# A change to a kernel

A Trainium2 kernel in Tile for eight cores. Each change is traced through the code before it is run; then its result is given, and at the end why.

## The inputs

From the reference program:

~~~python
kernel_name = 'mk_sandwich_d1_jaxref_r4_623ace'
~~~

The reference program's inputs, by name, type and shape, before any split over the cores:

~~~text
L0_attn_x: bfloat16 [2, 2048, 256]
L0_attn_ln1_g: bfloat16 [256]
L0_attn_ln1_b: bfloat16 [256]
L0_attn_ln2_g: bfloat16 [256]
L0_attn_ln2_b: bfloat16 [256]
L0_attn_time_decay: bfloat16 [256]
L0_attn_time_first: bfloat16 [256]
L0_attn_time_mix_k: bfloat16 [256]
L0_attn_time_mix_v: bfloat16 [256]
L0_attn_time_mix_r: bfloat16 [256]
L0_attn_att_Wk: bfloat16 [256, 256]
L0_attn_att_Wv: bfloat16 [256, 256]
L0_attn_att_Wr: bfloat16 [256, 256]
L0_attn_att_Wo: bfloat16 [256, 256]
L0_attn_cm_k: bfloat16 [256]
L0_attn_cm_r: bfloat16 [256]
L0_attn_ffn_Wk: bfloat16 [1024, 256]
L0_attn_ffn_Wr: bfloat16 [256, 256]
L0_attn_ffn_Wv: bfloat16 [256, 1024]
L0_ffn_ln1_g: bfloat16 [256]
L0_ffn_ln1_b: bfloat16 [256]
L0_ffn_ln2_g: bfloat16 [256]
L0_ffn_ln2_b: bfloat16 [256]
L0_ffn_Wq: bfloat16 [256, 256]
L0_ffn_Wk: bfloat16 [256, 256]
L0_ffn_Wv: bfloat16 [256, 256]
L0_ffn_Wo: bfloat16 [256, 256]
L0_ffn_Wg: bfloat16 [256, 8]
L0_ffn_W1: bfloat16 [8, 256, 1024]
L0_ffn_b1: bfloat16 [8, 1024]
L0_ffn_W2: bfloat16 [8, 1024, 256]
L0_ffn_b2: bfloat16 [8, 256]
~~~

## The kernel

This version passes the check below. Parts that the changes do not touch are left out, as marked.

~~~python
import contextlib
import numpy as np
from concourse import bass, mybir
F = mybir.dt.float32
HB = mybir.dt.bfloat16
FH = mybir.dt.float16
AF = mybir.ActivationFunctionType
ALU = mybir.AluOpType
AX = mybir.AxisListType
PSUM = bass.MemoryType.PSUM
EPS = 1e-5
GAMMA = 3.4
L_LO, L_HI = 1e-25, 1e30
NEG = -1e38
def input_shard_spec():
    return {}
def _tables():
    tab = np.zeros((8, 26), np.float32)
    for pid in range(8):
        b, r = divmod(pid, 4)
        for R in range(8):
            rb, rr = divmod(R, 4)
# ... lines 23 to 29 left out
def kernel(tc, ins, outs):
    nc = tc.nc
    out = outs[0]
    A = lambda n: ins["L0_attn_" + n]
    B = lambda n: ins["L0_ffn_" + n]
    ALL = [list(range(8))]
    V, S, G, T, SY = nc.vector, nc.scalar, nc.gpsimd, nc.tensor, nc.sync
    pid = SY.partition_id()
    S.preload_act_table_set("natural_log_exp_and_others")
    c_tab = nc.inline_tensor(_tables(), name="c_tab")
    eye = np.eye(128, dtype=np.float32)
    c_eyeh = nc.inline_tensor(eye.astype(np.float16), name="c_eyeh")
    c_iota = nc.inline_tensor(np.arange(513, dtype=np.float32)[None], name="c_iota")
    ind8 = np.zeros((128, 8), np.float32)
    ind8[np.arange(128), np.arange(128) // 16] = 1.0
    c_ind8 = nc.inline_tensor(ind8, name="c_ind8")
    ind2 = np.zeros((128, 128), np.float32)
    ind2[32 * (np.arange(128) // 32) + 16, np.arange(128)] = 1.0
    c_ind2 = nc.inline_tensor(ind2, name="c_ind2")
    c_perm = nc.inline_tensor(np.array([[0, 1], [1, 0]], np.float16), name="c_perm")
    with tc.tile_pool(name="cp", bufs=1) as cp, contextlib.ExitStack() as _stk:
        xf = A("x")[:, :, :].rearrange("b t c -> (b t) c")
        xo = cp.tile([128, 4, 256], HB, name="xo")
        xh = cp.tile([2, 256], HB, name="xh")
        SY.dma_start(out=xo[:], in_=xf[bass.ds(pid * 512, 512), :].rearrange("(n p) c -> p n c", p=128))
        ph = (pid * 512 + 4095) & 4095
        ph2 = (pid * 512 + 4094) & 4095
        SY.dma_start(out=xh[0:1, :], in_=xf[bass.ds(ph, 1), :])
        SY.dma_start(out=xh[1:2, :], in_=xf[bass.ds(ph2, 1), :])
        tab = cp.tile([128, 26], F, name="tab")
        SY.dma_start(out=tab[:], in_=c_tab[bass.ds(pid, 1), :].to_broadcast([128, 26]))
        identh = cp.tile([128, 128], FH, name="identh")
        S.dma_start(out=identh[:], in_=c_eyeh[:, :])
        identb = cp.tile([128, 128], HB, name="identb")
        V.tensor_copy(identb[:], identh[:])
        prow = cp.tile([15, 256], HB, name="prow")
        names = [A("ln1_g"), A("ln1_b"), A("time_mix_k"), A("time_mix_v"), A("time_mix_r"), A("time_decay"),
                 A("time_first"), A("ln2_g"), A("ln2_b"), A("cm_k"), A("cm_r"), B("ln1_g"), B("ln1_b"),
                 B("ln2_g"), B("ln2_b")]
        for i, n in enumerate(names):
            (S, G)[i % 2].dma_start(out=prow[i:i + 1, :], in_=n[:].unsqueeze(0))
        perm = cp.tile([2, 2], FH, name="perm")
        S.dma_start(out=perm[:], in_=c_perm[:, :])
        def wload(name, src, eng, rows):
            t = cp.tile([128, rows // 128, src.shape[1]], HB, name=name)
            eng.dma_start(out=t[:], in_=src[:, :].rearrange("(n p) c -> p n c", p=128))
            return t
        wk_r = wload("wk_r", A("att_Wk"), S, 256)
        wv_r = wload("wv_r", A("att_Wv"), S, 256)
        wr_r = wload("wr_r", A("att_Wr"), S, 256)
        wo_r = wload("wo_r", A("att_Wo"), G, 256)
        fk_r = wload("fk_r", A("ffn_Wk"), G, 1024)
        fr_r = wload("fr_r", A("ffn_Wr"), G, 256)
        fv_r = wload("fv_r", A("ffn_Wv"), G, 256)
        iota = cp.tile([128, 513], F, name="iota")
        S.dma_start(out=iota[:], in_=c_iota[:, :].to_broadcast([128, 513]))
        ind8t = cp.tile([128, 8], F, name="ind8t")
        S.dma_start(out=ind8t[:], in_=c_ind8[:, :])
        ind2t = cp.tile([128, 128], F, name="ind2t")
        S.dma_start(out=ind2t[:], in_=c_ind2[:, :])
        wq = wload("wq", B("Wq"), G, 256)
        wk = wload("wk", B("Wk"), G, 256)
        wv = wload("wv", B("Wv"), G, 256)
        wo = wload("wo", B("Wo"), G, 256)
        wg = wload("wg", B("Wg"), G, 256)
        b1r = cp.tile([64, 128], HB, name="b1r")
        G.dma_start(out=b1r[:], in_=B("b1")[:, :].rearrange("e (n f) -> (e n) f", f=128))
        b2t = cp.tile([8, 256], HB, name="b2t")
        G.dma_start(out=b2t[:], in_=B("b2")[:, :])
        y = cp.tile([128, 4, 256], F, name="y")
        z0 = cp.tile([128, 4, 256], F, name="z0")
        hmask, hneg = tab[:, 24:25], tab[:, 25:26]
        def bn(pool, src, n, P=128, tag=""):
            mv = pool.tile([P, n, 2], F, name="mv" + tag)
            for i in range(n):
                st = pool.tile([P, 6], F, name="st" + tag, bufs=4)
                V.bn_stats(st[:], src(i))
                V.bn_aggr(mv[:, i, :], st[:])
            return mv
        def rstd(pool, mv, n, scale, bias, P=128, tag=""):
            r = pool.tile([P, n], F, name="rs" + tag)
            S.activation(r[:], mv[:, :, 1], AF.Ln, scale=scale, bias=bcol(bias)[:P, :])
            S.activation(r[:], r[:], AF.Exp, scale=-0.5)
            return r
        bc = {}
        def bcol(v):
            if v not in bc:
                t = cp.tile([128, 1], F, name="bc%d" % len(bc))
                V.memset(t[:], v)
                bc[v] = t
            return bc[v]
        E1 = EPS * EPS
        bcol(E1)
        bcol(EPS)
        bcol(1.0)
        bcol(1e-12)
        with tc.tile_pool(name="ap", bufs=1) as ap, tc.tile_pool(name="aps", bufs=1, space=PSUM) as pp:
            def tp():
                return pp.tile([128, 2, 512], FH, name="tp", bufs=2)
            def mm():
                return pp.tile([128, 512], F, name="mm", bufs=5)
            mvh = bn(ap, lambda i: xh[:, :], 1, P=2, tag="h")
            mv = bn(ap, lambda i: xo[:, i, :], 4, tag="a")
            s2h = rstd(ap, mvh, 1, 1 + EPS, E1, P=2, tag="h2")
            s2 = rstd(ap, mv, 4, 1 + EPS, E1, tag="a2")
            s1h = rstd(ap, mvh, 1, 1.0, EPS, P=2, tag="h1")
            s1 = rstd(ap, mv, 4, 1.0, EPS, tag="a1")
            zz = ap.tile([128, 4, 256], FH, name="zz")
            zh = ap.tile([2, 256], FH, name="zh")
# ... lines 139 to 141 left out
            x0 = ap.tile([128, 4, 256], F, name="x0")
            x0h = ap.tile([2, 256], F, name="x0h")
# ... lines 144 to 146 left out
            ptp = pp.tile([128, 2, 16], HB, name="sm", bufs=1)
            for ct in range(2):
                T.transpose(ptp[:, ct, 0:15], prow[:, ct * 128:(ct + 1) * 128], identb[:15, :15])
            pT = cp.tile([128, 2, 16], F, name="pT")
            V.tensor_copy(pT[:, :, 0:15], ptp[:, :, 0:15])
            par = lambda i, ct: pT[:, ct, i:i + 1]
            om = cp.tile([128, 2, 3], F, name="om")
            V.tensor_scalar(om[:], pT[:, :, 2:5], -1.0, 1.0, op0=ALU.mult, op1=ALU.add)
            wdec = cp.tile([128, 2], F, name="wdec")
            S.activation(wdec[:], pT[:, :, 5], AF.Exp)
            V.tensor_scalar(wdec[:], wdec[:], -1.0, None, op0=ALU.mult)
            def wT(dst_fn, src, nrow, ncol):
                for ct in range(ncol):
                    for r0 in range(0, nrow, 4):
                        n = min(4, nrow - r0)
                        t = pp.tile([128, 512], HB, name="tw", bufs=2, tag="tp")
                        for r in range(n):
                            T.transpose(t[:, r * 128:(r + 1) * 128], src[:, r0 + r, ct * 128:(ct + 1) * 128], identb[:])
                        dst_fn(ct, r0 * 128, n * 128, t)
            wcur = cp.tile([128, 3, 2, 256], FH, name="wcur")
            wprv = cp.tile([128, 3, 2, 256], FH, name="wprv")
            for j, wr_ in enumerate((wk_r, wv_r, wr_r)):
                def f(ct, o, n, t, j=j):
                    S.activation(wcur[:, j, ct, :], t[:, :256], AF.Copy, scale=par(2 + j, ct))
                    V.tensor_scalar(wprv[:, j, ct, :], t[:, :256], om[:, ct, j:j + 1], None, op0=ALU.mult)
                wT(f, wr_, 2, 2)
            xaT = ap.tile([128, 2, 514], FH, name="xaT")
            zt = tp()
            for ct in range(2):
                for i in range(4):
                    T.transpose(zt[:, ct, i * 128:(i + 1) * 128], zz[:, i, ct * 128:(ct + 1) * 128], identh[:])
            zth = pp.tile([128, 2, 2], FH, name="sm", bufs=1)
            for ct in range(2):
# ... lines 180 to 185 left out
            kS = ap.tile([128, 2, 513], F, name="kS")
            vS = ap.tile([128, 2, 513], F, name="vS")
            er = ap.tile([128, 2, 513], F, name="er")
            psh = pp.tile([128, 6], F, name="sm", bufs=1)
# ... lines 190 to 209 left out
            st = ap.tile([128, 3, 2, 513], F, name="st")
# ... lines 211 to 217 left out
            e1 = ap.tile([128, 2, 511], F, name="e1")
            e2 = ap.tile([128, 2, 511], F, name="e2")
            e2v = ap.tile([128, 2, 511], F, name="e2v")
# ... lines 221 to 231 left out
            sm = ap.tile([128, 3, 2], F, name="smr")
            V.tensor_copy(sm[:], st[:, :, :, 512])
            sall = ap.tile([128, 8, 3, 2], F, name="sall")
            with tc.collective(replica_groups=ALL, shared_outs=[sall[:]], sems=1) as cc:
                cc.remote_dma_broadcast_einops(sall[:].rearrange("p r s o -> p r (s o)"), sm[:].rearrange("p s o -> p (s o)"),
                                               remote_sem=cc.sems[0], repeat="R p f -> S p R f")
                cc.wait_inc(cc.sems[0], 16, acquire=[sall[:]])
            ku = ap.tile([128, 2, 513], F, name="ku")
            for ot in range(2):
                V.tensor_scalar(ku[:, ot, :], kS[:, ot, :], par(6, ot), None, op0=ALU.add)
            m1 = ap.tile([128, 2, 513], F, name="m1")
            V.tensor_max(m1[:], ku[:], ppx[:])
            S.activation(er[:], er[:], AF.Exp, scale=-1.0)
            cw = ap.tile([128, 2, 8], F, name="cw")
            for ot in range(2):
                V.scalar_tensor_tensor(cw[:, ot, :], tab[:, 0:8], wdec[:, ot:ot + 1], tab[:, 16:24], op0=ALU.mult, op1=ALU.add)
            woT = cp.tile([128, 2, 256], HB, name="woT")
            wT(lambda ct, o, n, t: S.copy(woT[:, ct, o:o + n], t[:, :n]), wo_r, 2, 2)
            fkT = cp.tile([128, 2, 1024], HB, name="fkT")
            wT(lambda ct, o, n, t: S.copy(fkT[:, ct, o:o + n], t[:, :n]), fk_r, 8, 2)
            frT = cp.tile([128, 2, 256], HB, name="frT")
            wT(lambda ct, o, n, t: S.copy(frT[:, ct, o:o + n], t[:, :n]), fr_r, 2, 2)
            fvT = cp.tile([128, 8, 256], HB, name="fvT")
            wT(lambda ct, o, n, t: S.copy(fvT[:, ct, o:o + n], t[:, :n]), fv_r, 2, 8)
            pall = ap.tile([128, 2, 8], F, name="pall")
            V.tensor_add(pall[:], cw[:], sall[:, :, 2, :].rearrange("p r o -> p o r"))
            pm = ap.tile([128, 2], F, name="pm")
            V.reduce_max(pm[:], pall[:], axis=AX.X)
            V.tensor_sub(pall[:], pall[:], pm[:].unsqueeze(2).to_broadcast([128, 2, 8]))
            S.activation(pall[:], pall[:], AF.Exp)
            ab = ap.tile([128, 2, 2], F, name="ab")
            V.tensor_mul(pall[:], pall[:], tab[:, 8:16].unsqueeze(1).to_broadcast([128, 2, 8]))
            for s_ in range(2):
                abx = ap.tile([128, 2, 8], F, name="abx", bufs=2)
                V.tensor_mul(abx[:], pall[:], sall[:, :, s_, :].rearrange("p r o -> p o r"))
                V.reduce_sum(ab[:, s_, :], abx[:], axis=AX.X)
            D = ap.tile([128, 2, 513], F, name="D")
            for ot in range(2):
                V.tensor_scalar(D[:, ot, :], iota[:], wdec[:, ot:ot + 1], pm[:, ot:ot + 1], op0=ALU.mult, op1=ALU.add)
            rw = ap.tile([128, 2, 513], FH, name="rw")
            X = ap.tile([128, 3, 2, 513], F, name="X")
            num = ap.tile([128, 2, 513], F, name="num")
            den = ap.tile([128, 2, 513], F, name="den")
# ... lines 275 to 292 left out
            x1 = ap.tile([128, 4, 256], F, name="x1")
            x1h = ap.tile([1, 256], F, name="x1h")
# ... lines 295 to 307 left out
            z2 = ap.tile([128, 4, 256], FH, name="zz")
            z2h = ap.tile([1, 256], FH, name="z2h")
# ... lines 310 to 312 left out
            xcT = ap.tile([128, 2, 513], FH, name="xcT")
            zt = tp()
            zth = pp.tile([128, 2, 2], FH, name="sm", bufs=1)
# ... lines 316 to 323 left out
            df = ap.tile([128, 2, 512], FH, name="df")
            xk2 = ap.tile([128, 2, 512], FH, name="xk2")
            xr2 = ap.tile([128, 2, 512], FH, name="xr2")
# ... lines 327 to 331 left out
            kk = ap.tile([128, 8, 512], HB, name="kk")
            for h in range(8):
# ... lines 334 to 336 left out
                rl = ap.tile([128, 512], FH, name="rl", bufs=3)
                S.activation(rl[:], ps[:], AF.Relu)
                V.tensor_mul(kk[:, h, :], rl[:], rl[:])
            sg = ap.tile([128, 4, 256], F, name="sg")
# ... lines 341 to 348 left out
            x2 = ap.tile([128, 4, 256], F, name="x2")
# ... lines 350 to 363 left out
            z4 = ap.tile([128, 4, 256], FH, name="zz")
# ... lines 365 to 368 left out
            wkg = ap.tile([128, 2, 256], FH, name="wkg")
# ... lines 370 to 375 left out
            zT = ap.tile([128, 2, 512], FH, name="zT")
            hT = ap.tile([128, 2, 512], FH, name="hT")
# ... lines 378 to 380 left out
            ks = ap.tile([128, 2, 512], FH, name="ks")
            qs = ap.tile([128, 2, 512], FH, name="qs")
            sqk = ap.tile([128, 2, 512], F, name="sqk")
            sqq = ap.tile([128, 2, 512], F, name="sqq")
            vs = ap.tile([128, 8, 4, 32], FH, name="vs")
# ... lines 386 to 403 left out
            nk = ap.tile([8, 2], F, name="nk")
            cs = ap.tile([8, 2, 512], F, name="cs")
            csh = ap.tile([8, 2, 512], FH, name="csh")
# ... lines 407 to 415 left out
            Kt = cp.tile([128, 8, 512], FH, name="Kt")
            Qt = cp.tile([128, 8, 512], FH, name="Qt")
            Vr = cp.tile([128, 8, 4, 32], FH, name="Vr")
            G.memset(Kt[:], -1.0)
            G.memset(Qt[:], 0.0)
            with tc.collective(replica_groups=ALL, shared_outs=[Kt[:], Qt[:], Vr[:]], sems=3) as cc:
# ... lines 422 to 428 left out
                for hl in range(2):
                    cc.remote_dma_broadcast_einops(Qt[32 * hl + 16:32 * hl + 17], csh[:, hl, :], remote_sem=cc.sems[1],
                                                   rearrange="R (S d) t -> S d R t", sizes=dict(d=1))
                cc.wait_inc(cc.sems[0], 32, acquire=[Kt[:]])
                cc.wait_inc(cc.sems[1], 64, acquire=[Qt[:]])
                cc.wait_inc(cc.sems[2], 16, acquire=[Vr[:]])
            SY.dma_start(out=Kt[64:128, 4:8, :], in_=Kt[0:64, 4:8, :])
            S.dma_start(out=Qt[64:128, 4:8, :], in_=Qt[0:64, 4:8, :])
        wp = _stk.enter_context(tc.tile_pool(name="wp", bufs=1))
        w1 = wp.tile([128, 8, 2, 1024], HB, name="w1")
        w2 = wp.tile([128, 8, 8, 256], HB, name="w2")
        for e in range(8):
            G.dma_start(out=w1[:, e], in_=B("W1")[e, :, :].rearrange("(n p) f -> p n f", p=128))
            G.dma_start(out=w2[:, e], in_=B("W2")[e, :, :].rearrange("(n p) d -> p n d", p=128))
        Va = wp.tile([128, 8, 4, 2, 32], FH, name="Va")
        V.memset(Va[:], 1.0)
        V.tensor_copy(Va[:, :, :, :, 0:16], Vr[:].rearrange("p r i (h d) -> p r i h d", h=2))
        ctx = wp.tile([64, 8, 512], FH, name="ctx")
        with tc.tile_pool(name="tp", bufs=1) as bp, tc.tile_pool(name="tps", bufs=1, space=PSUM) as pp:
            NB = 3
            for rd in range(4):
                qsl = slice(rd * 128, (rd + 1) * 128)
                acc = pp.tile([128, 512], F, name="acc", bufs=2)
                units = [(kt, b, hl) for kt in range(16) for b in range(2) for hl in range(2)]
                for g0 in range(0, 64, NB):
                    g = units[g0:g0 + NB]
                    sp = pp.tile([128, NB, 512], F, name="sp", bufs=2)
                    for i, (kt, b, hl) in enumerate(g):
                        j = 32 * (2 * b + hl)
                        T.matmul(sp[:, i, :], lhsT=Kt[j:j + 17, 4 * b + kt // 4, (kt % 4) * 128:(kt % 4 + 1) * 128],
                                 rhs=Qt[j:j + 17, 4 * b:4 * b + 4, qsl], start=True, stop=True)
                    pt = bp.tile([128, NB, 512], HB, name="pt", bufs=4)
                    S.activation(pt[:, :len(g), :], sp[:, :len(g), :], AF.Exp)
                    for i, (kt, b, hl) in enumerate(g):
                        j = 32 * (2 * b + hl)
                        T.matmul(acc[j:j + 32, :], lhsT=Va[:, 4 * b + kt // 4, kt % 4, hl, :], rhs=pt[:, i, :],
                                 start=kt == 0, stop=kt == 15)
                ac = bp.tile([128, 512], F, name="ac", bufs=2)
                V.tensor_copy(ac[:], acc[:])
                lb = pp.tile([128, 512], F, name="acc", bufs=2)
                T.matmul(lb[:], lhsT=ind2t[:], rhs=ac[:], start=True, stop=True)
                rc = bp.tile([128, 512], F, name="rc", bufs=2)
                V.reciprocal(rc[:], lb[:])
                for b in range(2):
                    V.tensor_mul(ctx[0:64, 4 * b:4 * b + 4, qsl],
                                 ac[64 * b:64 * b + 64, :].rearrange("p (r t) -> p r t", r=4),
                                 rc[64 * b:64 * b + 64, :].rearrange("p (r t) -> p r t", r=4))
        cT = wp.tile([128, 2, 512], FH, name="cT")
        with tc.collective(replica_groups=ALL, shared_outs=[cT[:]], sems=1) as cc:
            for hl in range(2):
                cc.remote_dma_broadcast_einops(cT[:, hl, :], ctx[32 * hl:32 * hl + 16], remote_sem=cc.sems[0],
                                               rearrange="R d S t -> S (R d) t")
            cc.wait_inc(cc.sems[0], 32, acquire=[cT[:]])
        with tc.tile_pool(name="ep", bufs=1) as ep, tc.tile_pool(name="eps", bufs=1, space=PSUM) as pp:
            def mm():
                return pp.tile([128, 512], F, name="mm", bufs=3)
            xb = ep.tile([128, 4, 256], F, name="xb")
            for i in range(4):
                ps = mm()
                for hl in range(2):
                    T.matmul(ps[:, :256], lhsT=cT[:, hl, i * 128:(i + 1) * 128], rhs=wo[:, hl, :], start=hl == 0, stop=hl == 1)
                V.tensor_add(xb[:, i, :], ps[:, :256], z0[:, i, :])
            mv5 = bn(ep, lambda i: xb[:, i, :], 4, tag="a")
            t6 = rstd(ep, mv5, 4, 1.0, EPS, tag="a1")
            z5 = ep.tile([128, 4, 256], FH, name="z5")
            for i in range(4):
                V.tensor_scalar(z5[:, i, :], xb[:, i, :], mv5[:, i, 0:1], t6[:, i:i + 1], op0=ALU.subtract, op1=ALU.mult)
            zt = pp.tile([128, 2, 512], FH, name="tp", bufs=1)
            for ct in range(2):
                for i in range(4):
                    T.transpose(zt[:, ct, i * 128:(i + 1) * 128], z5[:, i, ct * 128:(ct + 1) * 128], identh[:])
            xt = ep.tile([128, 2, 512], FH, name="xt")
            for ct in range(2):
                V.tensor_scalar(xt[:, ct, :], zt[:, ct, :], par(13, ct), par(14, ct), op0=ALU.mult, op1=ALU.add)
            lg = pp.tile([128, 4, 8], F, name="mm", bufs=3)
            for i in range(4):
                for ct in range(2):
                    T.matmul(lg[:, i, :], lhsT=xt[:, ct, i * 128:(i + 1) * 128], rhs=wg[:, ct, :], start=ct == 0, stop=ct == 1)
            lgs = ep.tile([128, 4, 8], F, name="lgs")
            V.tensor_copy(lgs[:], lg[:])
            srt = ep.tile([128, 4, 8], F, name="srt")
            wt = ep.tile([128, 4, 8], F, name="wt")
            for i in range(4):
                V.max(srt[:, i, :], lgs[:, i, :])
                V.tensor_scalar(wt[:, i, :], lgs[:, i, :], srt[:, i, 0:1], None, op0=ALU.subtract)
            S.activation(wt[:], wt[:], AF.Exp)
            ws = ep.tile([128, 4], F, name="ws")
            for i in range(4):
                V.scalar_tensor_tensor(wt[:, i, :], lgs[:, i, :], srt[:, i, 1:2], wt[:, i, :], op0=ALU.is_ge, op1=ALU.mult)
            V.reduce_sum(ws[:], wt[:], axis=AX.X)
            V.reciprocal(ws[:], ws[:])
            for i in range(4):
                V.tensor_scalar(wt[:, i, :], wt[:, i, :], ws[:, i:i + 1], None, op0=ALU.mult)
            wth = ep.tile([128, 4, 8], FH, name="wth")
            V.tensor_copy(wth[:], wt[:])
            wtT = pp.tile([8, 512], FH, name="tp", bufs=1)
            for i in range(4):
                T.transpose(wtT[:, i * 128:(i + 1) * 128], wth[:, i, :], identh[:])
            wts = ep.tile([8, 512], FH, name="wts")
            V.tensor_copy(wts[:], wtT[:])
            b1p = pp.tile([128, 64], HB, name="tp", bufs=1)
            T.transpose(b1p[:], b1r[:], identb[:64, :64])
            b1T = ep.tile([128, 64], F, name="b1T")
            V.tensor_copy(b1T[:], b1p[:])
            for i in range(4):
                ps = mm()
                T.matmul(ps[:, :256], lhsT=wts[:, i * 128:(i + 1) * 128], rhs=b2t[:], start=True, stop=True)
                V.tensor_add(xb[:, i, :], ps[:, :256], xb[:, i, :])
            for e in range(8):
                h1 = ep.tile([128, 8, 512], FH, name="h1", bufs=2)
                for f in range(8):
                    ps = mm()
                    for ct in range(2):
                        T.matmul(ps[:], lhsT=w1[:, e, ct, f * 128:(f + 1) * 128], rhs=xt[:, ct, :], start=ct == 0, stop=ct == 1)
                    S.activation(h1[:, f, :], ps[:], AF.Gelu_apprx_tanh, bias=b1T[:, e * 8 + f:e * 8 + f + 1])
                for i in range(4):
                    yp = pp.tile([128, 256], F, name="yp", bufs=4)
                    for f in range(8):
                        T.matmul(yp[:], lhsT=h1[:, f, i * 128:(i + 1) * 128], rhs=w2[:, e, f, :], start=f == 0, stop=f == 7)
                    V.scalar_tensor_tensor(xb[:, i, :], yp[:], wt[:, i, e:e + 1], xb[:, i, :], op0=ALU.mult, op1=ALU.add)
            S.preload_act_table_set("natural_log_exp_and_others")
            mv6 = bn(ep, lambda i: xb[:, i, :], 4, tag="a")
            t7 = rstd(ep, mv6, 4, 1.0, EPS, tag="a1")
            ob = ep.tile([128, 4, 256], HB, name="ob")
            oall = ep.tile([128, 8, 4 * 256], HB, name="oall")
            for i in range(4):
                V.tensor_scalar(xb[:, i, :], xb[:, i, :], mv6[:, i, 0:1], t7[:, i:i + 1], op0=ALU.subtract, op1=ALU.mult)
                V.tensor_add(ob[:, i, :], xb[:, i, :], y[:, i, :])
            with tc.collective(replica_groups=ALL, shared_outs=[oall[:]], sems=1) as cc:
                cc.remote_dma_broadcast_einops(oall[:], ob[:].rearrange("p i c -> p (i c)"), remote_sem=cc.sems[0],
                                               repeat="R p f -> S p R f")
                cc.wait_inc(cc.sems[0], 16, acquire=[oall[:]])
            of = out[:, :, :].rearrange("b t c -> (b t) c")
            for r in range(8):
                (SY, S)[r % 2].dma_start(out=of[r * 512:(r + 1) * 512, :].rearrange("(n p) c -> p n c", p=128),
                                         in_=oall[:, r, :].rearrange("p (n c) -> p n c", n=4))
~~~

## The check

Each version is built for the chip and then run in the instruction-level simulator with its race detector on. The run must end, and the outputs must be finite and agree with the reference within bounds. A version can fail by a data race, a semaphore race, a deadlock, NaN or inf, wrong values, a read of memory that it has not written, or a refusal by the build. The simulator fills memory that was never written with NaN and refuses most reads of bytes that still belong to an earlier tile. Tile gives a tile its slot at its first write; tiles of one tag take their slots in the order in which the code first writes them, while other ready work may be reordered; a deadlock over slots is found when the kernel is built.

## Change 1, to the kernel above

~~~diff
--- before.py
+++ after.py
@@ -43,11 +43,13 @@
     ind8 = np.zeros((128, 8), np.float32)
     ind8[np.arange(128), np.arange(128) // 16] = 1.0
     c_ind8 = nc.inline_tensor(ind8, name="c_ind8")
-    ind2 = np.zeros((128, 128), np.float32)
-    ind2[32 * (np.arange(128) // 32) + 16, np.arange(128)] = 1.0
-    c_ind2 = nc.inline_tensor(ind2, name="c_ind2")
+    sel = np.zeros((8, 8, 128), np.float16)
+    sel[np.arange(8), np.arange(8), :] = 1.0
+    c_sel = nc.inline_tensor(sel, name="c_sel")
     c_perm = nc.inline_tensor(np.array([[0, 1], [1, 0]], np.float16), name="c_perm")
     with tc.tile_pool(name="cp", bufs=1) as cp, contextlib.ExitStack() as _stk:
+        astk = contextlib.ExitStack()
+        ap = astk.enter_context(tc.tile_pool(name="ap", bufs=1))
         xf = A("x")[:, :, :].rearrange("b t c -> (b t) c")
         xo = cp.tile([128, 4, 256], HB, name="xo")
         xh = cp.tile([2, 256], HB, name="xh")
@@ -70,23 +72,23 @@
             (S, G)[i % 2].dma_start(out=prow[i:i + 1, :], in_=n[:].unsqueeze(0))
         perm = cp.tile([2, 2], FH, name="perm")
         S.dma_start(out=perm[:], in_=c_perm[:, :])
-        def wload(name, src, eng, rows):
-            t = cp.tile([128, rows // 128, src.shape[1]], HB, name=name)
+        def wload(name, src, eng, rows, pool=cp):
+            t = pool.tile([128, rows // 128, src.shape[1]], HB, name=name)
             eng.dma_start(out=t[:], in_=src[:, :].rearrange("(n p) c -> p n c", p=128))
             return t
-        wk_r = wload("wk_r", A("att_Wk"), S, 256)
-        wv_r = wload("wv_r", A("att_Wv"), S, 256)
-        wr_r = wload("wr_r", A("att_Wr"), S, 256)
-        wo_r = wload("wo_r", A("att_Wo"), G, 256)
-        fk_r = wload("fk_r", A("ffn_Wk"), G, 1024)
-        fr_r = wload("fr_r", A("ffn_Wr"), G, 256)
-        fv_r = wload("fv_r", A("ffn_Wv"), G, 256)
-        iota = cp.tile([128, 513], F, name="iota")
+        wk_r = wload("wk_r", A("att_Wk"), S, 256, ap)
+        wv_r = wload("wv_r", A("att_Wv"), S, 256, ap)
+        wr_r = wload("wr_r", A("att_Wr"), S, 256, ap)
+        wo_r = wload("wo_r", A("att_Wo"), G, 256, ap)
+        fk_r = wload("fk_r", A("ffn_Wk"), G, 1024, ap)
+        fr_r = wload("fr_r", A("ffn_Wr"), G, 256, ap)
+        fv_r = wload("fv_r", A("ffn_Wv"), G, 256, ap)
+        iota = ap.tile([128, 513], F, name="iota")
         S.dma_start(out=iota[:], in_=c_iota[:, :].to_broadcast([128, 513]))
         ind8t = cp.tile([128, 8], F, name="ind8t")
         S.dma_start(out=ind8t[:], in_=c_ind8[:, :])
-        ind2t = cp.tile([128, 128], F, name="ind2t")
-        S.dma_start(out=ind2t[:], in_=c_ind2[:, :])
+        selt = cp.tile([8, 8, 128], FH, name="selt")
+        S.dma_start(out=selt[:], in_=c_sel[:, :, :])
         wq = wload("wq", B("Wq"), G, 256)
         wk = wload("wk", B("Wk"), G, 256)
         wv = wload("wv", B("Wv"), G, 256)
@@ -123,7 +125,7 @@
         bcol(EPS)
         bcol(1.0)
         bcol(1e-12)
-        with tc.tile_pool(name="ap", bufs=1) as ap, tc.tile_pool(name="aps", bufs=1, space=PSUM) as pp:
+        with astk, tc.tile_pool(name="aps", bufs=1, space=PSUM) as pp:
             def tp():
                 return pp.tile([128, 2, 512], FH, name="tp", bufs=2)
             def mm():
@@ -163,8 +165,8 @@
                         for r in range(n):
                             T.transpose(t[:, r * 128:(r + 1) * 128], src[:, r0 + r, ct * 128:(ct + 1) * 128], identb[:])
                         dst_fn(ct, r0 * 128, n * 128, t)
-            wcur = cp.tile([128, 3, 2, 256], FH, name="wcur")
-            wprv = cp.tile([128, 3, 2, 256], FH, name="wprv")
+            wcur = ap.tile([128, 3, 2, 256], FH, name="wcur")
+            wprv = ap.tile([128, 3, 2, 256], FH, name="wprv")
             for j, wr_ in enumerate((wk_r, wv_r, wr_r)):
                 def f(ct, o, n, t, j=j):
                     S.activation(wcur[:, j, ct, :], t[:, :256], AF.Copy, scale=par(2 + j, ct))
@@ -245,13 +247,17 @@
             cw = ap.tile([128, 2, 8], F, name="cw")
             for ot in range(2):
                 V.scalar_tensor_tensor(cw[:, ot, :], tab[:, 0:8], wdec[:, ot:ot + 1], tab[:, 16:24], op0=ALU.mult, op1=ALU.add)
-            woT = cp.tile([128, 2, 256], HB, name="woT")
+            b1p = pp.tile([128, 64], HB, name="tw", bufs=2, tag="tp")
+            T.transpose(b1p[:], b1r[:], identb[:64, :64])
+            b1T = cp.tile([128, 64], F, name="b1T")
+            V.tensor_copy(b1T[:], b1p[:])
+            woT = ap.tile([128, 2, 256], HB, name="woT")
             wT(lambda ct, o, n, t: S.copy(woT[:, ct, o:o + n], t[:, :n]), wo_r, 2, 2)
-            fkT = cp.tile([128, 2, 1024], HB, name="fkT")
+            fkT = ap.tile([128, 2, 1024], HB, name="fkT")
             wT(lambda ct, o, n, t: S.copy(fkT[:, ct, o:o + n], t[:, :n]), fk_r, 8, 2)
-            frT = cp.tile([128, 2, 256], HB, name="frT")
+            frT = ap.tile([128, 2, 256], HB, name="frT")
             wT(lambda ct, o, n, t: S.copy(frT[:, ct, o:o + n], t[:, :n]), fr_r, 2, 2)
-            fvT = cp.tile([128, 8, 256], HB, name="fvT")
+            fvT = ap.tile([128, 8, 256], HB, name="fvT")
             wT(lambda ct, o, n, t: S.copy(fvT[:, ct, o:o + n], t[:, :n]), fv_r, 2, 8)
             pall = ap.tile([128, 2, 8], F, name="pall")
             V.tensor_add(pall[:], cw[:], sall[:, :, 2, :].rearrange("p r o -> p o r"))
@@ -443,122 +449,152 @@
         Va = wp.tile([128, 8, 4, 2, 32], FH, name="Va")
         V.memset(Va[:], 1.0)
         V.tensor_copy(Va[:, :, :, :, 0:16], Vr[:].rearrange("p r i (h d) -> p r i h d", h=2))
-        ctx = wp.tile([64, 8, 512], FH, name="ctx")
+        onesh = wp.tile([128, 1], FH, name="onesh")
+        V.memset(onesh[:], 1.0)
+        of = out[:, :, :].rearrange("b t c -> (b t) c")
+        NB = 3
+        def attend(bp, pp, good):
+            def ms(shape=(128, 256), dt=F):
+                return pp.tile(list(shape), dt, name="ms", bufs=2)
+            def post(rd, acc):
+                last = rd == 3
+                ac = bp.tile([64, 8, 128], F, name="ac", bufs=2)
+                for b in range(2):
+                    V.tensor_copy(ac[:, 4 * b:4 * b + 4, :], acc[64 * b:64 * b + 64, :].rearrange("p (r t) -> p r t", r=4))
+                cl = bp.tile([128, 2, 2, 128], F, name="cl", bufs=2)
+                with tc.collective(replica_groups=ALL, shared_outs=[cl[:]], sems=1) as cc:
+                    for s_ in range(2):
+                        for hl in range(2):
+                            o = 32 * hl + 16 * s_
+                            cc.remote_dma_broadcast_einops(cl[:, s_, hl, :], ac[o:o + 16], remote_sem=cc.sems[0],
+                                                           rearrange="R d S t -> S (R d) t")
+                    cc.wait_inc(cc.sems[0], 64, acquire=[cl[:]])
+                yield
+                gd = bp.tile([128, 2, 128], F, name="gd", bufs=2)
+                V.tensor_scalar(gd[:], cl[:, 1], L_LO, None, op0=ALU.is_ge)
+                V.scalar_tensor_tensor(gd[:], cl[:, 1], L_HI, gd[:], op0=ALU.is_le, op1=ALU.mult, accum_out=good[:, rd:rd + 1])
+                rc = bp.tile([128, 2, 128], F, name="rc", bufs=2)
+                V.reciprocal(rc[:], cl[:, 1])
+                cn = bp.tile([128, 2, 128], FH, name="cn", bufs=2)
+                V.tensor_mul(cn[:], cl[:, 0], rc[:])
+                yield
+                xb = bp.tile([128, 256], F, name="xb", bufs=2)
+                ps = ms()
+                for hl in range(2):
+                    T.matmul(ps[:], lhsT=cn[:, hl, :], rhs=wo[:, hl, :], start=hl == 0, stop=hl == 1)
+                V.tensor_add(xb[:], ps[:], z0[:, rd, :])
+                mv = bn(bp, lambda i: xb[:], 1, tag="e")
+                t6 = rstd(bp, mv, 1, 1.0, EPS, tag="e")
+                z5 = bp.tile([128, 256], FH, name="z5", bufs=2)
+                V.tensor_scalar(z5[:], xb[:], mv[:, 0, 0:1], t6[:], op0=ALU.subtract, op1=ALU.mult)
+                yield
+                zt = ms((128, 512), FH)
+                xt = bp.tile([128, 2, 128], FH, name="xt", bufs=2)
+                for ct in range(2):
+                    T.transpose(zt[:, ct * 128:(ct + 1) * 128], z5[:, ct * 128:(ct + 1) * 128], identh[:])
+                for ct in range(2):
+                    V.tensor_scalar(xt[:, ct, :], zt[:, ct * 128:(ct + 1) * 128], par(13, ct), par(14, ct), op0=ALU.mult, op1=ALU.add)
+                yield
+                lg = ms()
+                for ct in range(2):
+                    T.matmul(lg[:, 0:8], lhsT=xt[:, ct, :], rhs=wg[:, ct, :], start=ct == 0, stop=ct == 1)
+                lgs = bp.tile([128, 8], F, name="lgs", bufs=2)
+                srt = bp.tile([128, 8], F, name="srt", bufs=2)
+                wt = bp.tile([128, 8], F, name="wt", bufs=2)
+                ws = bp.tile([128, 1], F, name="ws", bufs=2)
+                V.tensor_copy(lgs[:], lg[:, 0:8])
+                V.max(srt[:], lgs[:])
+                V.tensor_scalar(wt[:], lgs[:], srt[:, 0:1], None, op0=ALU.subtract)
+                S.activation(wt[:], wt[:], AF.Exp)
+                V.scalar_tensor_tensor(wt[:], lgs[:], srt[:, 1:2], wt[:], op0=ALU.is_ge, op1=ALU.mult, accum_out=ws[:])
+                V.reciprocal(ws[:], ws[:])
+                wth = bp.tile([128, 8], FH, name="wth", bufs=2)
+                V.tensor_scalar(wth[:], wt[:], ws[:], None, op0=ALU.mult)
+                yield
+                hp = bp.tile([128, 64, 128], FH, name="hp", bufs=1)
+                for f2 in range(32):
+                    ps = ms((128, 2, 128))
+                    for k in range(2):
+                        e, f = divmod(2 * f2 + k, 8)
+                        for ct in range(2):
+                            T.matmul(ps[:, k, :], lhsT=w1[:, e, ct, f * 128:(f + 1) * 128], rhs=xt[:, ct, :], start=ct == 0, stop=ct == 1)
+                    V.tensor_add(hp[:, 2 * f2:2 * f2 + 2, :], ps[:], b1T[:, 2 * f2:2 * f2 + 2].unsqueeze(2).to_broadcast([128, 2, 128]))
+                    if f2 == 3:
+                        wtT = ms((128, 512), FH)
+                        T.transpose(wtT[0:8, 0:128], wth[:], identh[:])
+                        wts = bp.tile([8, 128], FH, name="wts", bufs=2)
+                        V.tensor_copy(wts[:], wtT[0:8, 0:128])
+                        wb = bp.tile([128, 8, 128], FH, name="wb", bufs=1)
+                        for e2 in range(4):
+                            ps = ms((128, 2, 128))
+                            for k in range(2):
+                                T.matmul(ps[:, k, :], lhsT=selt[:, 2 * e2 + k, :], rhs=wts[:], start=True, stop=True)
+                            V.tensor_copy(wb[:, 2 * e2:2 * e2 + 2, :], ps[:])
+                    if f2 % 2:
+                        yield
+                h1 = bp.tile([128, 64, 128], FH, name="h1", bufs=1)
+                step = 8 if last else 64
+                for o in range(0, 64, step):
+                    S.activation(h1[:, o:o + step, :], hp[:, o:o + step, :], AF.Gelu_apprx_tanh)
+                if last:
+                    S.preload_act_table_set("natural_log_exp_and_others")
+                yield
+                yp = ms()
+                T.matmul(yp[:], lhsT=wts[:], rhs=b2t[:], start=True, stop=False)
+                for e in range(8):
+                    V.tensor_mul(h1[:, 8 * e:8 * e + 8, :], h1[:, 8 * e:8 * e + 8, :], wb[:, e, :].unsqueeze(1).to_broadcast([128, 8, 128]))
+                    for f in range(8):
+                        T.matmul(yp[:], lhsT=h1[:, 8 * e + f, :], rhs=w2[:, e, f, :], start=False, stop=e == 7 and f == 7)
+                    yield
+                V.tensor_add(xb[:], yp[:], xb[:])
+                mv = bn(bp, lambda i: xb[:], 1, tag="f")
+                t7 = rstd(bp, mv, 1, 1.0, EPS, tag="f")
+                ob = bp.tile([128, 256], HB, name="ob", bufs=2)
+                V.tensor_scalar(xb[:], xb[:], mv[:, 0, 0:1], t7[:], op0=ALU.subtract, op1=ALU.mult)
+                V.tensor_add(ob[:], xb[:], y[:, rd, :])
+                oall = bp.tile([128, 8, 256], HB, name="oall", bufs=2)
+                with tc.collective(replica_groups=ALL, shared_outs=[oall[:]], sems=1) as cc:
+                    cc.remote_dma_broadcast_einops(oall[:], ob[:], remote_sem=cc.sems[0], repeat="R p f -> S p R f")
+                    cc.wait_inc(cc.sems[0], 16, acquire=[oall[:]])
+                o4 = of.rearrange("(r i p) c -> i p r c", r=8, p=128)
+                for h in range(2):
+                    SY.dma_start(out=o4[rd, :, 4 * h:4 * h + 4, :], in_=oall[:, 4 * h:4 * h + 4, :])
+                yield
+            units = [(rd, kt, b, hl) for rd in range(4) for kt in range(16) for b in range(2) for hl in range(2)]
+            groups = [units[i:i + NB] for i in range(0, 256, NB)]
+            accs, pend, bg, due = {}, [], [], 0.0
+            def av(g, pt):
+                for i, (rd, kt, b, hl) in enumerate(g):
+                    if (kt, b, hl) == (0, 0, 0):
+                        accs[rd] = pp.tile([128, 512], F, name="acc", bufs=1)
+                    j = 32 * (2 * b + hl)
+                    T.matmul(accs[rd][j:j + 32, :], lhsT=Va[:, 4 * b + kt // 4, kt % 4, hl, :], rhs=pt[:, i, :],
+                             start=kt == 0, stop=kt == 15)
+                    if (kt, b, hl) == (15, 1, 1):
+                        bg.append(post(rd, accs[rd]))
+                        next(bg[-1])
+            for n, g in enumerate(groups):
+                sp = pp.tile([128, NB, 512], F, name="sp", bufs=2)
+                for i, (rd, kt, b, hl) in enumerate(g):
+                    j = 32 * (2 * b + hl)
+                    T.matmul(sp[:, i, :], lhsT=Kt[j:j + 17, 4 * b + kt // 4, (kt % 4) * 128:(kt % 4 + 1) * 128],
+                             rhs=Qt[j:j + 17, 4 * b:4 * b + 4, rd * 128:(rd + 1) * 128], start=True, stop=True)
+                pt = bp.tile([128, NB, 512], HB, name="pt", bufs=4)
+                S.activation(pt[:, :len(g), :], sp[:, :len(g), :], AF.Exp)
+                pend.append((g, pt))
+                if len(pend) > 2:
+                    av(*pend.pop(0))
+                if bg and n % 22 >= 6:
+                    due += 2
+                    while due >= 1 and bg:
+                        due -= 1
+                        if next(bg[0], 0) == 0:
+                            bg.pop(0)
+            while pend:
+                av(*pend.pop(0))
+            for t_ in bg:
+                for _ in t_:
+                    pass
+        good = wp.tile([128, 4], F, name="good")
         with tc.tile_pool(name="tp", bufs=1) as bp, tc.tile_pool(name="tps", bufs=1, space=PSUM) as pp:
-            NB = 3
-            for rd in range(4):
-                qsl = slice(rd * 128, (rd + 1) * 128)
-                acc = pp.tile([128, 512], F, name="acc", bufs=2)
-                units = [(kt, b, hl) for kt in range(16) for b in range(2) for hl in range(2)]
-                for g0 in range(0, 64, NB):
-                    g = units[g0:g0 + NB]
-                    sp = pp.tile([128, NB, 512], F, name="sp", bufs=2)
-                    for i, (kt, b, hl) in enumerate(g):
-                        j = 32 * (2 * b + hl)
-                        T.matmul(sp[:, i, :], lhsT=Kt[j:j + 17, 4 * b + kt // 4, (kt % 4) * 128:(kt % 4 + 1) * 128],
-                                 rhs=Qt[j:j + 17, 4 * b:4 * b + 4, qsl], start=True, stop=True)
-                    pt = bp.tile([128, NB, 512], HB, name="pt", bufs=4)
-                    S.activation(pt[:, :len(g), :], sp[:, :len(g), :], AF.Exp)
-                    for i, (kt, b, hl) in enumerate(g):
-                        j = 32 * (2 * b + hl)
-                        T.matmul(acc[j:j + 32, :], lhsT=Va[:, 4 * b + kt // 4, kt % 4, hl, :], rhs=pt[:, i, :],
-                                 start=kt == 0, stop=kt == 15)
-                ac = bp.tile([128, 512], F, name="ac", bufs=2)
-                V.tensor_copy(ac[:], acc[:])
-                lb = pp.tile([128, 512], F, name="acc", bufs=2)
-                T.matmul(lb[:], lhsT=ind2t[:], rhs=ac[:], start=True, stop=True)
-                rc = bp.tile([128, 512], F, name="rc", bufs=2)
-                V.reciprocal(rc[:], lb[:])
-                for b in range(2):
-                    V.tensor_mul(ctx[0:64, 4 * b:4 * b + 4, qsl],
-                                 ac[64 * b:64 * b + 64, :].rearrange("p (r t) -> p r t", r=4),
-                                 rc[64 * b:64 * b + 64, :].rearrange("p (r t) -> p r t", r=4))
-        cT = wp.tile([128, 2, 512], FH, name="cT")
-        with tc.collective(replica_groups=ALL, shared_outs=[cT[:]], sems=1) as cc:
-            for hl in range(2):
-                cc.remote_dma_broadcast_einops(cT[:, hl, :], ctx[32 * hl:32 * hl + 16], remote_sem=cc.sems[0],
-                                               rearrange="R d S t -> S (R d) t")
-            cc.wait_inc(cc.sems[0], 32, acquire=[cT[:]])
-        with tc.tile_pool(name="ep", bufs=1) as ep, tc.tile_pool(name="eps", bufs=1, space=PSUM) as pp:
-            def mm():
-                return pp.tile([128, 512], F, name="mm", bufs=3)
-            xb = ep.tile([128, 4, 256], F, name="xb")
-            for i in range(4):
-                ps = mm()
-                for hl in range(2):
-                    T.matmul(ps[:, :256], lhsT=cT[:, hl, i * 128:(i + 1) * 128], rhs=wo[:, hl, :], start=hl == 0, stop=hl == 1)
-                V.tensor_add(xb[:, i, :], ps[:, :256], z0[:, i, :])
-            mv5 = bn(ep, lambda i: xb[:, i, :], 4, tag="a")
-            t6 = rstd(ep, mv5, 4, 1.0, EPS, tag="a1")
-            z5 = ep.tile([128, 4, 256], FH, name="z5")
-            for i in range(4):
-                V.tensor_scalar(z5[:, i, :], xb[:, i, :], mv5[:, i, 0:1], t6[:, i:i + 1], op0=ALU.subtract, op1=ALU.mult)
-            zt = pp.tile([128, 2, 512], FH, name="tp", bufs=1)
-            for ct in range(2):
-                for i in range(4):
-                    T.transpose(zt[:, ct, i * 128:(i + 1) * 128], z5[:, i, ct * 128:(ct + 1) * 128], identh[:])
-            xt = ep.tile([128, 2, 512], FH, name="xt")
-            for ct in range(2):
-                V.tensor_scalar(xt[:, ct, :], zt[:, ct, :], par(13, ct), par(14, ct), op0=ALU.mult, op1=ALU.add)
-            lg = pp.tile([128, 4, 8], F, name="mm", bufs=3)
-            for i in range(4):
-                for ct in range(2):
-                    T.matmul(lg[:, i, :], lhsT=xt[:, ct, i * 128:(i + 1) * 128], rhs=wg[:, ct, :], start=ct == 0, stop=ct == 1)
-            lgs = ep.tile([128, 4, 8], F, name="lgs")
-            V.tensor_copy(lgs[:], lg[:])
-            srt = ep.tile([128, 4, 8], F, name="srt")
-            wt = ep.tile([128, 4, 8], F, name="wt")
-            for i in range(4):
-                V.max(srt[:, i, :], lgs[:, i, :])
-                V.tensor_scalar(wt[:, i, :], lgs[:, i, :], srt[:, i, 0:1], None, op0=ALU.subtract)
-            S.activation(wt[:], wt[:], AF.Exp)
-            ws = ep.tile([128, 4], F, name="ws")
-            for i in range(4):
-                V.scalar_tensor_tensor(wt[:, i, :], lgs[:, i, :], srt[:, i, 1:2], wt[:, i, :], op0=ALU.is_ge, op1=ALU.mult)
-            V.reduce_sum(ws[:], wt[:], axis=AX.X)
-            V.reciprocal(ws[:], ws[:])
-            for i in range(4):
-                V.tensor_scalar(wt[:, i, :], wt[:, i, :], ws[:, i:i + 1], None, op0=ALU.mult)
-            wth = ep.tile([128, 4, 8], FH, name="wth")
-            V.tensor_copy(wth[:], wt[:])
-            wtT = pp.tile([8, 512], FH, name="tp", bufs=1)
-            for i in range(4):
-                T.transpose(wtT[:, i * 128:(i + 1) * 128], wth[:, i, :], identh[:])
-            wts = ep.tile([8, 512], FH, name="wts")
-            V.tensor_copy(wts[:], wtT[:])
-            b1p = pp.tile([128, 64], HB, name="tp", bufs=1)
-            T.transpose(b1p[:], b1r[:], identb[:64, :64])
-            b1T = ep.tile([128, 64], F, name="b1T")
-            V.tensor_copy(b1T[:], b1p[:])
-            for i in range(4):
-                ps = mm()
-                T.matmul(ps[:, :256], lhsT=wts[:, i * 128:(i + 1) * 128], rhs=b2t[:], start=True, stop=True)
-                V.tensor_add(xb[:, i, :], ps[:, :256], xb[:, i, :])
-            for e in range(8):
-                h1 = ep.tile([128, 8, 512], FH, name="h1", bufs=2)
-                for f in range(8):
-                    ps = mm()
-                    for ct in range(2):
-                        T.matmul(ps[:], lhsT=w1[:, e, ct, f * 128:(f + 1) * 128], rhs=xt[:, ct, :], start=ct == 0, stop=ct == 1)
-                    S.activation(h1[:, f, :], ps[:], AF.Gelu_apprx_tanh, bias=b1T[:, e * 8 + f:e * 8 + f + 1])
-                for i in range(4):
-                    yp = pp.tile([128, 256], F, name="yp", bufs=4)
-                    for f in range(8):
-                        T.matmul(yp[:], lhsT=h1[:, f, i * 128:(i + 1) * 128], rhs=w2[:, e, f, :], start=f == 0, stop=f == 7)
-                    V.scalar_tensor_tensor(xb[:, i, :], yp[:], wt[:, i, e:e + 1], xb[:, i, :], op0=ALU.mult, op1=ALU.add)
-            S.preload_act_table_set("natural_log_exp_and_others")
-            mv6 = bn(ep, lambda i: xb[:, i, :], 4, tag="a")
-            t7 = rstd(ep, mv6, 4, 1.0, EPS, tag="a1")
-            ob = ep.tile([128, 4, 256], HB, name="ob")
-            oall = ep.tile([128, 8, 4 * 256], HB, name="oall")
-            for i in range(4):
-                V.tensor_scalar(xb[:, i, :], xb[:, i, :], mv6[:, i, 0:1], t7[:, i:i + 1], op0=ALU.subtract, op1=ALU.mult)
-                V.tensor_add(ob[:, i, :], xb[:, i, :], y[:, i, :])
-            with tc.collective(replica_groups=ALL, shared_outs=[oall[:]], sems=1) as cc:
-                cc.remote_dma_broadcast_einops(oall[:], ob[:].rearrange("p i c -> p (i c)"), remote_sem=cc.sems[0],
-                                               repeat="R p f -> S p R f")
-                cc.wait_inc(cc.sems[0], 16, acquire=[oall[:]])
-            of = out[:, :, :].rearrange("b t c -> (b t) c")
-            for r in range(8):
-                (SY, S)[r % 2].dma_start(out=of[r * 512:(r + 1) * 512, :].rearrange("(n p) c -> p n c", p=128),
-                                         in_=oall[:, r, :].rearrange("p (n c) -> p n c", n=4))
+            attend(bp, pp, good)
~~~

### Trace

1. The hunks, in order.
 - `ind2`/`c_ind2` become `sel`/`c_sel`, [8, 8, 128] fp16; `astk` opens pool `ap` early.
 - `wload` gains a `pool` argument. Seven weights and `iota` go to `ap`; `selt` [8, 8, 128] replaces `ind2t`.
 - The `with` takes `astk`; `wcur`, `wprv`, `woT`, `fkT`, `frT`, `fvT` move to `ap`.
 - `b1p` is transposed early under tag `tp`; `b1T` lives in `cp`.
 - The attention and expert stages become `attend`. Its PSUM tags are `sp` (bufs=2), `acc` (bufs=1) and `ms` (bufs=2), with four `cl` collectives, four `oall` collectives, and output written per `rd`.

2. Selection matrix. `sel[np.arange(8), np.arange(8), :] = 1.0` makes slice e of `selt` all ones on partition e and zero elsewhere. `lhsT=selt[:, 2 * e2 + k, :]` is [8, 128] and `wts` is [8, 128], so the product repeats row e of `wts` on 128 partitions. For e2=0 the slices are 0 and 1; for e2=3 they are 6 and 7. All of `wb` is written before its first read in the expert loop.

3. Moved pools. Does anything in `ap` get read after `with astk` ends? The late stage reads `wo`, `wg`, `w1`, `w2`, `b2t`, `b1T`, `selt`, `identh`, `z0`, `y` and `par` through `pT`. All of these are in `cp` or `wp`. `iota` is read for `D`, and `fvT` belongs to the first stage; some of that stage's readers are left out. In the printed lines nothing outlives the pool.

4. Early `b1p`. The tile is [128, 64] bf16 under tag `tp`, and `identb[:64, :64]` matches the 64 input partitions. `V.tensor_copy(b1T[:], b1p[:])` is its only read, so the slot frees at once. Column e*8+f of `b1T` holds row (e n) of `b1r`, as the add into `hp` expects.

5. Accumulator with one slot. Groups of three cross a boundary at unit 64: group 21 holds units 63, 64 and 65. In `av`, unit 63 is (15, 1, 1) of rd 0, so `next(bg[-1])` traces both copies out of `acc` and the collective before unit 64 creates rd 1's tile. The readers precede the new writer, and neither copy depends on that writer, so no slot cycle arises. For rd 3 the last unit is 255, in group 85, handled in `while pend`.

6. Normalisation. `Va` is ones in columns 16 to 31, so each head's rows 16 to 31 of `acc` hold the denominator. With o = 32*hl + 16*s_, `ac[o:o + 16]` covers 0:16, 32:48, 16:32 and 48:64. Receiver partition is R*16+d, the old `cT` layout. Four broadcasts are met by `wait_inc(cc.sems[0], 64` at 16 each, and `acquire=[cl[:]]` orders the reads. `good` is written but never read, so its accumulation sense cannot alter the output.

7. Generator pace. Does rd 2's `cl` overtake rd 0's use? A post has five early steps, 16 yields in the f2 loop, one after Gelu, eight expert yields and one at the end, with one step taken immediately. That is about 30 further steps; 16 of each 22 groups advance two, about 32 per 21.3 groups. Posts run from `bg[0]`, and `cl` and `ac` have two slots, so their release is traced in time.

8. Expert stage. `hp` columns 2*f2 and 2*f2+1 are written for f2=0, 15 and 31 as 0:2, 30:32 and 62:64. Gelu reads all 64, in steps of 8 when `last`. `yp` begins with the bias matmul, `start=True`, and the 64 following matmuls accumulate; its last has `stop=True`. No other `ms` tile is traced between. The output view `(r i p) c -> i p r c` gives row r*512 + rd*128 + p, correct for rd 0 through 3.

9. SBUF. Late-stage bytes per partition: visible `cp` about 37,900 (`Kt` 8192, `Qt` 8192, `y` 4096, `z0` 4096, four weights 4096, the rest smaller). `wp` has 32768 + 32768 + 4096 plus small tiles, about 69,700. `tp` has `hp` 32768, `h1` 16384, `pt` 12288, `ac` 8192, `oall` 8192, `cl` 4096 and smaller tiles, about 95,300. The total, near 202,900, is under the roughly 208 KiB (212,992 bytes) usable on trn2 by the Trainium skill's SBUF page, with nearly 10 KiB over.

10. PSUM in pool `tps`. The Trainium skill's PSUM page gives 8 banks of 2 KiB per partition.
 - `sp`: 3 * 512 * 4 = 6144 bytes, three banks, times bufs=2 makes 6.
 - `acc`: 512 * 4 = 2048 bytes, one bank, times bufs=1 makes 7.
 - `ms`: 256 fp32, 512 fp16 or 2*128 fp32, each 1024 bytes. Tile pads a PSUM tile to one bank, so bufs=2 takes two banks and makes 9.
 The need is 18 KiB against 16 KiB.

11. Could the two `ms` slots share a bank? In raw bytes 12288 + 2048 + 2048 = 16384 fits exactly, so the shapes look chosen for that. Tile's rule is padding to a whole bank, with two live tiles never sharing one. The older pools agree: `tps` had 6 + 2 = 8; `eps` had `mm` 3, `tp` 1 and `yp` 4, with `yp` also 1024 bytes, making 8; `aps` had 2 + 5 + 1 = 8. None of those sums exceeds eight padded banks, so none shows packing.

12. Could the tags avoid coexisting? All three have a fixed slot count in one pool, open for all of `attend`. The `sp` stream runs through group 85 while `ms` tiles serve post 0 from about group 28 on, and `acc` is live beside them. No pool closes between them, so nothing returns a bank.

13. Weighing. Layout, counts and slot order close in steps 2 to 9. The one fault is the ninth PSUM bank, met when the kernel is built, before any instruction runs and on every schedule. The remaining doubt is packing of 1 KiB slots, which would make the total exactly eight. The forecast is a refusal for lack of PSUM space.

Verdict before the run: the build refuses it (chance of passing: 27 in 100).

### Result

The version was refused by the build.

~~~text
ValueError: Not enough space for pool "tps" with 18 kb per partition, max_allocated=0 in MemoryType.PSUM. There was 8 banks left
Pool allocated at kernel.py:662
~~~

## Trying a fix

Step 10 found it: the 18 kb for pool "tps" is nine padded banks, six for `sp`, one for `acc`, two for `ms`, against the message's 8 banks left. One bank must go; `ms` tiles are used serially, so one slot suffices and `NB` and `sp` stay.

~~~diff
--- before.py
+++ after.py
@@ -456,5 +456,5 @@
         def attend(bp, pp, good):
             def ms(shape=(128, 256), dt=F):
-                return pp.tile(list(shape), dt, name="ms", bufs=2)
+                return pp.tile(list(shape), dt, name="ms", bufs=1)
             def post(rd, acc):
                 last = rd == 3
~~~

With 6 + 1 + 1 = 8 banks the pool fits exactly. Each `ms` tile has its last read traced before the next tile's first write, `yp` is held across yields without another `ms` tile, and a new post's first step takes none, so no slot cycle is expected. The main risk is a second fault in the collectives or numerics that the refusal hid. Chance of passing: 82 in 100.

The patched version passed the check.

The run confirms that eight padded banks fit and that one `ms` slot causes no deadlock over slots; the feared second fault did not show. The patch cures the fault, though the patched version was not run on a chip. It gives up the overlap between filling one `ms` tile and reading the previous one. Another place, not tested here, is `NB = 3`: two banks fewer would serve if `NB` were 2.

## Why change 1 failed

The deciding rule is Tile's: a PSUM tile is padded to a whole bank and two live tiles never share one, so a second 1024-byte `ms` slot costs as much as a full-bank slot. Before the change the pool held only `sp` and two `acc` slots, exactly the banks there are. The change freed one of them and asked for two.

On a chip. The build refuses this version, so no program exists and nothing reaches a chip.

The trace in hindsight. Step 10 decided it, and its count is the message's own. The doubt left open in steps 11 and 13, whether two 1 KiB slots could share a bank, is settled by the refusal: each is padded to a bank.

Step 9 has a false part. `hp` is [128, 64, 128] fp16, so 64 * 128 * 2 = 16384 bytes, not 32768. That brings `tp` to about 78,900 and the total to about 186,500 bytes, so the margin is near 26 KiB, not 10; the conclusion stands. One figure in step 7 is off: 32 advances belong to 22 groups, so 21.3 groups give about 31, still enough for its 30 further steps.

Step 12's group 28 holds: post 0 is appended at n = 23, and 28 is the next n with `n % 22 >= 6`. Step 3 rested partly on left-out lines, such as those that read `fvT`. The trace named no second fault, and the run of the patched version showed none. Step 8's remark that no other `ms` tile is traced while `yp` is open is part of what lets that version do with one slot; the other part is that every other `ms` tile also has its last read traced before the next one's first write.

To carry over. When a change alters the tags, the tile sizes or the `bufs` of a PSUM pool, count whole 2 KiB banks per slot times `bufs` for every tag, add up all PSUM pools open at the same time, and compare with 8. A half-bank tile still costs a full bank in Tile, so a byte sum of exactly 16 KiB can be a bank too many.
